# A change to a kernel

A Trainium2 kernel in raw Bass. Each change is traced through the code before it is run; then its result is given, and at the end why.

## The inputs

The reference program's inputs, by name, type and shape:

~~~text
x: float32 [32, 128, 128]
ctx_1024: float32 [32, 128, 128]
mask_BxS2_bf1: bool [32, 128]
g_xattn: float32 [2]
g_ffn: float32 [2]
L0_xattn_wq: float32 [128, 128]
L0_xattn_bq: float32 [128]
L0_xattn_wk: float32 [128, 128]
L0_xattn_bk: float32 [128]
L0_xattn_wv: float32 [128, 128]
L0_xattn_bv: float32 [128]
L0_xattn_wo: float32 [128, 128]
L0_xattn_bo: float32 [128]
L0_ffn_gate_w: float32 [128, 8]
L0_ffn_gate_b: float32 [8]
L0_ffn_w1: float32 [8, 128, 512]
L0_ffn_b1: float32 [8, 512]
L0_ffn_w2: float32 [8, 512, 128]
L0_ffn_b2: float32 [8, 128]
L1_xattn_Wq: float32 [128, 128]
L1_xattn_bq: float32 [128]
L1_xattn_Wk: float32 [128, 128]
L1_xattn_bk: float32 [128]
L1_xattn_Wv: float32 [128, 128]
L1_xattn_bv: float32 [128]
L1_xattn_Wo: float32 [128, 128]
L1_xattn_bo: float32 [128]
L1_ffn_W1: float32 [8, 128, 512]
L1_ffn_b1: float32 [8, 512]
L1_ffn_W2: float32 [8, 512, 128]
L1_ffn_b2: float32 [8, 128]
L1_ffn_Wr: float32 [128, 8]
L1_ffn_br: float32 [8]
~~~

## The kernel

This version passes the check below. Parts that the changes do not touch are left out, as marked.

~~~python
import numpy as np
from contextlib import ExitStack
import concourse.bass as bass
from concourse import mybir
from concourse.alu_op_type import AluOpType as ALU
class Group:
    def __init__(self, layer, turn, ring):
        self.layer, self.turn, self.ring = layer, turn, ring
    def at(self, k):
        r = self.ring + k
        return Group(self.layer, self.turn + r // 3, r % 3)
    @property
    def g(self):
        return self.turn * 3 + self.ring
    def count(self, n_groups):
        return self.turn * 3 + (self.ring + n_groups * self.layer)
    def laps(self, n_groups):
        return self.turn + self.layer * len(range(self.ring, n_groups, 3))
def wait(eng, sem, value):
    if isinstance(value, int) and value <= 0:
        return
    eng.wait_ge(sem, value)
def alone(eng, sem, value):
    wait(eng, sem, value)
    if not isinstance(value, int):
        eng.nop(nofuse=True)
def flamingo_kernel(nc, x, ctx_1024, mask_BxS2_bf1, g_xattn, g_ffn,
# ... lines 28 to 34 left out
    ACT = mybir.ActivationFunctionType
    AX = mybir.AxisListType.X
    NB, S, DM = x.shape
    H, DK = 16, 8
    GB = 2
    NG = NB // GB
    W = GB * S
    NP = H // 2
    PRODUCTS = [(0, 0), (0, 1), (0, 2), (1, 0), (1, 1), (2, 0)]
    NPR = len(PRODUCTS)
    RUNS = [(0, 3), (3, 2), (5, 1)]
    RP = 2 * NPR * DK
    RS = RP + 3
    RT = RS + 6
    E, F = L0_ffn_w1.shape[0], L0_ffn_w1.shape[2]
    FC = F // 128
    T = 128
    NT = NB * S // T + E - 1
    EPS = 1e-5
    SCALE = float(np.float32(1.0) / np.sqrt(np.float32(DK)))
    FILL = 1e8
# ... lines 56 to 59 left out
    with stack:
        def sb(name, shape, dt=f32):
            return stack.enter_context(nc.sbuf_tensor(name, shape, dt))
        def sem(name):
            return stack.enter_context(nc.semaphore(name))
        def row(ap):
            return ap.rearrange("(a n) -> a n", a=1)
# ... lines 67 to 79 left out
        ident = sb("ident", [128, 128])
# ... lines 81 to 85 left out
        mval = sb("mval", [NB, S])
        mparts = sb("mparts", [NB, 3, S], bf16)
        mres = sb("mres", [NB, S])
        EW = 2 * F + FC + DM
        ex = sb("ex", [128, E, EW])
        b1T = sb("b1T", [128, 2, E * FC])
        b1n = sb("b1n", [E * FC, 2, 128])
# ... lines 93 to 102 left out
        cnt_i = sb("cnt_i", [128, 2, E], i32)
        slot_f, slot = sb("slot_f", [128, NB]), sb("slot", [128, NB], u32)
        past, texp_f, texp = sb("past", [1, NT, E]), sb("texp_f", [1, NT]), sb("texp", [1, NT], i32)
        stg = [sb(f"stg{u}", [128, EW]) for u in range(2)]
        xs = [sb(f"xs{u}", [128, DM]) for u in range(2)]
        xsT = [sb(f"xsT{u}", [128, T]) for u in range(2)]
        hb = [sb(f"hb{u}", [128, FC, T]) for u in range(2)]
        hT = [sb(f"hT{u}", [128, FC, T]) for u in range(2)]
        ys = [sb(f"ys{u}", [128, DM]) for u in range(2)]
# ... lines 112 to 124 left out
        P = sb("P", [128, 2, 512])
# ... lines 126 to 129 left out
        R = sb("R", [128, GB, 128])
# ... lines 131 to 137 left out
        SB = [stack.enter_context(nc.psum_tensor(f"SB{i}", [128, 512], f32)) for i in range(2)]
        ST = [stack.enter_context(nc.psum_tensor(f"ST{i}", [128, 512], f32)) for i in range(2)]
        PV = [stack.enter_context(nc.psum_tensor(f"PV{i}", [128, 512], f32)) for i in range(2)]
        M = [stack.enter_context(nc.psum_tensor(f"M{i}", [128, 512], f32)) for i in range(2)]
        q_dram = nc.dram_tensor("q_parts", [3, 3, 2 * DK, NP * 2 * W], bf16, kind="Internal").ap()
        k_dram = nc.dram_tensor("k_parts", [3, 3, 2 * DK, NP * W], bf16, kind="Internal").ap()
        m_dram = nc.dram_tensor("mask_parts", [3, NB * S], bf16, kind="Internal").ap()
        xs_dram = nc.dram_tensor("tokens_by_expert", [NT * T, DM], f32, kind="Internal").ap()
        ys_dram = nc.dram_tensor("expert_outputs", [NT * T, DM], f32, kind="Internal").ap()
        s_ex, s_b1l, s_b1t, s_b1s, s_xz = (sem(n) for n in (
            "experts_loaded", "b1_loaded", "b1_transposed", "b1_stored", "tokens_zeroed"))
        s_ri, s_rt = sem("route_constants"), sem("route_steps")
        s_rx, s_rc, s_slot = sem("route_exp"), sem("route_counts"), sem("slots_ready")
        s_sc = sem("tokens_scattered")
        s_sg = [sem(f"stage_filled{u}") for u in range(2)]
        s_xl = [sem(f"tile_loaded{u}") for u in range(2)]
        s_ysw = [sem(f"tile_written{u}") for u in range(2)]
        s_ft, s_fte, s_f1, s_fb, s_fg, s_f2, s_fy = (sem(n) for n in (
            "tile_transposed", "tileT_stored", "hidden_done", "hidden_biased", "hidden_gelu", "expert_done", "expert_stored"))
# ... lines 157 to 186 left out
        NXZ = -(-NT * T // 1024)
        expert_ins = [(L0_ffn_w1, L0_ffn_b1, L0_ffn_w2, L0_ffn_b2), (L1_ffn_W1, L1_ffn_b1, L1_ffn_W2, L1_ffn_b2)]
        NXD = 8
        def span(gr_):
            return bass.ds(gr_.g * GB, GB) if not isinstance(gr_.g, int) else slice(gr_.g * GB, gr_.g * GB + GB)
        def one(index):
            return bass.ds(index, 1) if not isinstance(index, int) else slice(index, index + 1)
        def cols(gr_):
            return bass.ds(gr_.g * W, W) if not isinstance(gr_.g, int) else slice(gr_.g * W, gr_.g * W + W)
        def turns(layer, step):
            def parts(g):
                return {"A1": -3 <= g <= NG - 4, "A2": -2 <= g <= NG - 3, "B": -1 <= g <= NG - 2,
                        "C": 0 <= g <= NG - 1, "D": 1 <= g <= NG}
            first, rounds = 2, (NG - 5) // 3
            for g in range(-3, first):
                step(Group(layer, g // 3, g % 3), **parts(g))
            yield rounds, lambda i: [step(Group(layer, i + (first + u) // 3, (first + u) % 3), **parts(first))
                                     for u in range(3)]
            for g in range(first + 3 * rounds, NG + 1):
                step(Group(layer, g // 3, g % 3), **parts(g))
        def tile_rows(i):
            return slice(i * T, i * T + T) if isinstance(i, int) else bass.ds(i * T, T)
        def tile_laps(L, i, u):
            return L * len(range(u, NT, 2)) + (i // 2)
        def experts(eng, L, step):
            for i in range(-2, 2):
                step(L, i, i % 2, T2=True, F1=i >= -1, F2=i >= 0)
            full = (NT - 2) // 2 * 2
            with eng.Fori(1, full // 2) as h:
                for u in range(2):
                    step(L, h * 2 + u, u, T2=True, F1=True, F2=True)
            for i in range(full, NT):
                step(L, i, i % 2, T2=i + 2 < NT, F1=i + 1 < NT, F2=True)
        def attention(eng, layer, step):
            for n, body in turns(layer, step):
                with eng.Fori(0, n) as i:
                    body(i)
        block = stack.enter_context(nc.Block())
        @block.sync
        def _(sp):
# ... lines 227 to 229 left out
            for n in range(NXD):
                k = NB // NXD
                sp.dma_start(x_sb[:, n * k:(n + 1) * k, :], x[n * k:(n + 1) * k].rearrange("b s d -> s b d")).then_inc(s_x, 16)
            sp.dma_start(maskrep[:, :], mask_BxS2_bf1.rearrange("b s -> (b s)").partition_broadcast(128)).then_inc(s_mk, 16)
            sp.dma_start(mask8[:, :], mask_BxS2_bf1).then_inc(s_mk, 16)
            def expert_loads(L):
                w1, b1, w2, b2 = expert_ins[L]
                sp.dma_start(ex[:, :, 0:F], w1.rearrange("e p n -> p e n")).then_inc(s_ex, 16)
                for c in range(FC):
                    sp.dma_start(ex[:, :, F + c * DM:F + (c + 1) * DM],
                                 w2[:, c * 128:(c + 1) * 128, :].rearrange("e p n -> p e n")).then_inc(s_ex, 16)
                sp.dma_start(ex[:, :, 2 * F + FC:EW], b2.partition_broadcast(128)).then_inc(s_ex, 16)
            for L in range(2):
                sp.dma_start(b1n[:, L, :], expert_ins[L][1].rearrange("e (c p) -> (e c) p", p=128)).then_inc(s_b1l, 16)
            expert_loads(0)
# ... lines 245 to 256 left out
            def step(c, A1, A2, B, C, D):
                a, a1 = c.at(2), c.at(3)
                if A1:
                    alone(sp, s_cTp, a1.count(NG) - 2)
                    sp.dma_start(cg[a1.ring][:, :, :], ctx_1024[span(a1)].rearrange("b s d -> s b d")).then_inc(s_c[a1.ring], 16)
                if A2:
                    j, N = a.ring, a.count(NG)
                    alone(sp, s_st, (N - 3) * 8 + 8)
                    if isinstance(a.g, int) and a.g == 0:
                        sp.wait_ge(s_cst, 12)
                        sp.wait_ge(s_kz, 6)
                        sp.wait_ge(s_mpw, 16)
                        sp.wait_ge(s_dz, 48)
                        sp.wait_ge(s_xz, NXZ * 16)
                    alone(sp, s_qs, N + 1)
                    for s in range(2):
                        sp.dma_start(q_dram[j][:, s * DK:(s + 1) * DK, :].rearrange("t d (p s n) -> s (d p) t n", p=NP, s=2)[s],
                                     qp[64 * s:64 * s + 64, :, :]).then_inc(s_qw[j], 16)
                    alone(sp, s_ks, N + 1)
                    sp.dma_start(k_dram[j].rearrange("t r (p n) -> (r p) t n", p=NP), kp[:, :, :]).then_inc(s_kw[j], 16)
                    alone(sp, s_qw[j], (a.laps(NG) + 1) * 32)
                    for n, runs in RUNS:
                        t = PRODUCTS[n][0]
                        sp.dma_start(Qst[j][2 * DK * n:2 * DK * (n + runs)].rearrange("r p s b q -> r (p s b q)"),
                                     q_dram[j, t:t + 1].to_broadcast([runs, 2 * DK, NP * 2 * W])).then_inc(s_qr[j], 16)
                    alone(sp, s_kw[j], (a.laps(NG) + 1) * 16)
                    for n, runs in RUNS:
                        t = PRODUCTS[n][1]
                        sp.dma_start(Kst[j][2 * DK * n:2 * DK * (n + runs)].rearrange("r p b k -> r (p b k)"),
                                     k_dram[j, t:t + runs].rearrange("t r n -> (t r) n")).then_inc(s_kr[j], 16)
                    if a.layer == 1:
                        src = m_dram[:, cols(a)].rearrange("r (o n) -> r o n", o=1).to_broadcast([3, NP, W])
                        sp.dma_start(Kst[j][RP:RS].rearrange("r p b k -> r p (b k)"), src).then_inc(s_kr[j], 16)
            def tile_load(L, i, u):
                alone(sp, s_ft, L * NT + i - 1)
                sp.dma_start(xs[u][:, :], xs_dram[tile_rows(i), :]).then_inc(s_xl[u], 16)
            def tile_store(L, i, u):
                alone(sp, s_fy, L * NT + i + 1)
                sp.dma_start(ys_dram[tile_rows(i), :], ys[u][:, :]).then_inc(s_ysw[u], 16)
            def slot_step(L, i, u, T2, F1, F2):
                if T2:
                    tile_load(L, i + 2, u)
                if F2:
                    tile_store(L, i, u)
            for L in range(1 if stage == 0 else 2):
                attention(sp, L, step)
                if stage == 0:
                    break
                sp.wait_ge(s_sc, (L + 1) * NB * 16)
                experts(sp, L, slot_step)
                if L == 0:
                    for u in range(2):
                        sp.wait_ge(s_sg[u], len(range(u, NT, 2)))
                    expert_loads(1)
            if stage > 0:
                for g in range(NG):
# ... lines 313 to 321 left out
        def k_loads(gr_):
            plain, masked = len(RUNS) * 16, (len(RUNS) + 1) * 16
            if gr_.layer == 0:
                return (gr_.turn + 1) * plain
            return len(range(gr_.ring, NG, 3)) * plain + (gr_.turn + 1) * masked
        @block.gpsimd
        def _(pool):
# ... lines 329 to 342 left out
            def split(src, res, parts, steps, base, done):
                pool.tensor_copy(parts(0), src).then_inc(steps, 1)
                pool.wait_ge(steps, base + 1)
                pool.tensor_tensor(res, src, parts(0), ALU.subtract).then_inc(steps, 1)
                alone(pool, steps, base + 2)
                pool.tensor_copy(parts(1), res).then_inc(steps, 1)
                pool.wait_ge(steps, base + 3)
                pool.tensor_tensor(parts(2), res, parts(1), ALU.subtract).then_inc(done, 1)
            def rests(src, res, parts, rounded, rest, done, N):
                pool.wait_ge(rounded, 2 * N + 1)
                pool.tensor_tensor(res, src, parts[:, 0, :], ALU.subtract).then_inc(rest, 1)
                pool.wait_ge(rounded, 2 * N + 2)
                pool.tensor_tensor(parts[:, 2, :], res, parts[:, 1, :], ALU.subtract).then_inc(done, 1)
            def max_split(gr_, b):
                n = gr_.count(NG) * GB + b
                pool.wait_ge(s_max, gr_.count(NG) * 8 + 4 * b + 4)
                alone(pool, s_mTp, n - 1)
                split(negm[:, b, :, :], nres[:, b, :, :], lambda t: negp[:, b, :, t, :], s_ni, n * 3, s_ns)
            def rstd(stats, mv, ve, rs, s_stat, s_v, s_pw, N):
                alone(pool, s_stat, N + 1)
                pool.tensor_scalar_add(ve[:, :], mv[:, :, 1], EPS).then_inc(s_v, 1)
                pool.wait_ge(s_v, N + 1)
                pool.tensor_tensor(rs[:, :], ve[:, :], half[:, :], ALU.pow).then_inc(s_pw, 1)
            def gather(gr_, indices, N):
                j = gr_.ring
                pool.tensor_copy(ixg[j][:, :], indices).then_inc(s_ix, 1)
                alone(pool, s_ix, N + 1)
                for b in range(GB):
                    pool.indirect_dma_start(
                        out=yg[j][:, b, :], out_offset=None, in_=ys_dram[:, :],
                        in_offset=bass.IndirectOffsetOnAxis(ap=ixg[j][:, b:b + 1], axis=0)).then_inc(s_yg[j], 16)
            def step(c, A1, A2, B, C, D):
                s, a, d, a1 = c.at(1), c.at(2), c.at(-1), c.at(3)
                if A1 and a1.layer == 1:
                    gather(a1, slot[:, span(a1)], a1.g)
                if C:
                    max_split(c, 1)
                if A2:
                    N = a.count(NG)
                    rests(Qf[:, :], qres[:, :], qp, s_qi, s_qt, s_qs, N)
                    rests(Kf[:, :], kres[:, :], kp, s_ki, s_kt, s_ks, N)
                    pool.wait_ge(s_xn, N + 1)
                    pool.tensor_tensor(x_sb[:, span(a), :], x_sb[:, span(a), :],
                                       bor[:, a.layer:a.layer + 1, :].to_broadcast([128, GB, DM]), ALU.add).then_inc(s_xb, 1)
                if D:
                    rstd(st2, mv2, ve2, rs2, s_ag2, s_v2, s_pw2, d.count(NG))
                if B:
                    max_split(s, 0)
                if A1:
                    rstd(st1, mv1, ve1, rs1, s_ag1, s_v1, s_pw1, a1.count(NG))
                if D:
                    pool.wait_ge(s_xn2, d.count(NG) + 1)
                    pool.tensor_copy(xn2[:, span(d), :], xn2g[:, :, :]).then_inc(s_x2k, 1)
# ... lines 396 to 399 left out
            pool.affine_select(out=tri[:, :], in_=tri[:, :], compare_op=ALU.is_gt, fill=0.0, base=0,
                               pattern=[[1, 128]], channel_multiplier=-1).then_inc(s_ri, 1)
            pool.memset(ones[:, :], 1.0).then_inc(s_ri, 1)
            def slot_step(L, i, u, T2, F1, F2):
                if F1:
                    t = i + 1
                    e = pool.value_load(texp[0:1, one(t)], min_val=0, max_val=E - 1)
                    wait(pool, s_fy, L * NT + t - 1)
                    pool.tensor_copy(stg[1 - u][:, :], ex[:, bass.ds(e, 1), :].rearrange("p o n -> p (o n)")
                                     ).then_inc(s_sg[1 - u], 1)
            pool.wait_ge(s_wo_s, 5)
            for L in range(1 if stage == 0 else 2):
                if L == 1:
                    for u in range(2):
                        pool.wait_ge(s_ysw[u], len(range(u, NT, 2)) * 16)
                attention(pool, L, step)
                if stage == 0:
                    break
                pool.wait_ge(s_slot, L + 1)
                pool.wait_ge(s_ex, (L + 1) * 6 * 16)
                pool.wait_ge(s_b1s, L + 2)
                if L == 0:
                    pool.wait_ge(s_xz, NXZ * 16)
                else:
                    for u in range(2):
                        pool.wait_ge(s_xl[u], len(range(u, NT, 2)) * 16)
                for b in range(NB):
                    if b == 0:
                        pool.wait_ge(s_x2k, NG * (L + 1))
                    pool.indirect_dma_start(
                        out=xs_dram[:, :], out_offset=bass.IndirectOffsetOnAxis(ap=slot[:, b:b + 1], axis=0),
                        in_=xn2[:, b, :], in_offset=None).then_inc(s_sc, 16)
                experts(pool, L, slot_step)
            if stage > 0:
                for u in range(2):
                    pool.wait_ge(s_ysw[u], 2 * len(range(u, NT, 2)) * 16)
                for g in range(NG):
                    gr_ = Group(2, g // 3, g % 3)
# ... lines 438 to 441 left out
        def _(act):
            for L in range(2):
                for n in (0, 1):
                    act.dma_start(bnat[2 * L + n:2 * L + n + 1, :], row(bqkvo[L][n])).then_inc(s_bk, 16)
                act.dma_start(bvr[:, L, :], bqkvo[L][2].partition_broadcast(128)).then_inc(s_b, 16)
                act.dma_start(bor[:, L, :], bqkvo[L][3].partition_broadcast(128)).then_inc(s_b, 16)
                act.dma_start(gw[:, L, :], gates[L][0]).then_inc(s_b, 16)
                act.dma_start(gb[:, L, :], gates[L][1].partition_broadcast(128)).then_inc(s_b, 16)
# ... lines 450 to 453 left out
            def first_part(gr_, src, parts, ready, written, each, rounded):
                N = gr_.count(NG)
                act.wait_ge(ready, N + 1)
                if not (isinstance(N, int) and N == 0):
                    before = Group(0, (NG - 1) // 3, (NG - 1) % 3) if isinstance(gr_.g, int) and gr_.g == 0 else gr_.at(-1)
                    act.wait_ge(written[before.ring], (before.laps(NG) + 1) * each)
                act.activation(parts[:, 0, :], src[:, :], ACT.Copy).then_inc(rounded, 1)
            def second_part(gr_, res, parts, rest, rounded):
                act.wait_ge(rest, gr_.count(NG) + 1)
                act.activation(parts[:, 1, :], res[:, :], ACT.Copy).then_inc(rounded, 1)
            def keep_max(gr_, b):
                n = gr_.count(NG) * GB + b
                act.wait_ge(s_mTp, n + 1)
                wait(act, s_md[b], (gr_.count(NG)) * 32)
                act.activation(mT[:, b, :], M[b][0:48, 0:64].bitcast(bf16), ACT.Copy).then_inc(s_mTe, 1)
                act.wait_ge(s_mTe, n + 1)
                for s in range(2):
                    act.dma_start(Qst[gr_.ring][RS + 3 * s:RS + 3 * s + 3, :, s, b, :],
                                  mT[24 * s:24 * s + 24, b, :]).then_inc(s_md[b], 16)
            def step(c, A1, A2, B, C, D):
                s, a, d = c.at(1), c.at(2), c.at(-1)
                for n in range(8):
                    if C:
                        m = c.count(NG) * 8 + n
                        act.wait_ge(s_st, m + 1)
                        wait(act, s_pv, m - 1)
                        act.activation(P[:, n % 2, :], ST[n % 2][:, :], ACT.Exp).then_inc(s_exp, 1)
                    if n == 0 and A2:
                        act.wait_ge(s_xT, a.count(NG) + 1)
                        wait(act, s_q, a.count(NG))
                        act.activation(xT[:, :], M[0][:, 0:W], ACT.Copy).then_inc(s_xTe, 1)
                    if n == 1:
                        if C:
                            keep_max(c, 1)
                        if A2:
                            act.wait_ge(s_q, a.count(NG) + 1)
                            wait(act, s_qs, a.count(NG))
                            act.activation(Qf[:, :], M[0][:, 0:W], ACT.Identity, scale=SCALE,
                                           bias=bcol[:, 2 * a.layer:2 * a.layer + 1]).then_inc(s_qf, 1)
                            first_part(a, Qf, qp, s_qf, s_qw, 32, s_qi)
                    if n == 2 and A2:
                        act.wait_ge(s_cTp, a.count(NG) + 1)
                        wait(act, s_v, a.count(NG))
                        act.activation(cgT[:, :], M[1][:, 0:W], ACT.Copy).then_inc(s_cTe, 1)
                    if n == 2 and A2:
                        second_part(a, qres, qp, s_qt, s_qi)
                    if n == 3 and A2:
                        if a.layer == 0:
                            act.wait_ge(s_k, a.count(NG) + 1)
                            wait(act, s_ks, a.count(NG))
                            act.activation(Kf[:, :], M[0][:, 0:W], ACT.Identity, bias=bcol[:, 1:2]).then_inc(s_kf, 1)
                        first_part(a, Kf, kp, s_kf, s_kw, 16, s_ki)
                    if n == 4 and A2:
                        second_part(a, kres, kp, s_kt, s_ki)
                    if n == 5 and B:
                        keep_max(s, 0)
                    if n == 6 and D:
                        act.wait_ge(s_x2T, d.count(NG) + 1)
                        wait(act, s_lg, d.count(NG))
                        act.activation(x2T[:, :], M[1][:, 0:W], ACT.Copy).then_inc(s_x2Te, 1)
            def slot_step(L, i, u, T2, F1, F2):
                if T2:
                    n = L * NT + i + 2
                    act.wait_ge(s_ft, n + 1)
                    wait(act, s_f1, n - 1)
                    act.activation(xsT[u][:, :], M[u][:, 0:T], ACT.Copy).then_inc(s_fte, 1)
                if F1:
                    n = L * NT + i + 1
                    act.wait_ge(s_fb, n + 1)
                    wait(act, s_f2, n - 1)
                    act.activation(hT[1 - u][:, :, :], hb[1 - u][:, :, :], ACT.Gelu).then_inc(s_fg, 1)
            act.wait_ge(s_wo_s, 5)
            for L in range(1 if stage == 0 else 2):
                attention(act, L, step)
# ... lines 528 to 533 left out
        def _(dve):
# ... lines 535 to 581 left out
            def norm(gr_, b):
                n = gr_.count(NG) * GB + b
                dve.wait_ge(s_pv, gr_.count(NG) * 8 + 4 * b + 4)
                dve.reciprocal(R[:, b, :], PV[b][:, 128:256]).then_inc(s_rec, 1)
                dve.wait_ge(s_rec, n + 1)
                wait(dve, s_wo, n - 1)
                dve.tensor_tensor(cT[:, b, :], PV[b][:, 0:128], R[:, b, :], ALU.mult).then_inc(s_nrm, 1)
            def x_add(gr_, b):
                n = gr_.count(NG) * GB + b
                dve.wait_ge(s_wo, n + 1)
                dve.wait_ge(s_xb, gr_.count(NG) + 1)
                at = one(gr_.g * GB + b)
                dve.tensor_tensor(x_sb[:, at, :], x_sb[:, at, :],
                                  PV[b][:, 256:384].rearrange("p (o n) -> p o n", o=1), ALU.add).then_inc(s_xa, 1)
            def x_update(gr_, layer, N, j):
                dve.wait_ge(s_yg[j], (gr_.turn + 1 + (layer - 1) * len(range(j, NG, 3))) * GB * 16)
                for b in range(GB):
                    at = one(gr_.g * GB + b)
                    dve.scalar_tensor_tensor(x_sb[:, at, :], yg[j][:, b:b + 1, :], gate[:, at], x_sb[:, at, :],
                                             ALU.mult, ALU.add).then_inc(s_xu, 1)
            def stats(gr_, st, mv, s_stat, s_agg, s_used, N):
                alone(dve, s_used, N)
                for b in range(GB):
                    dve.bn_stats(st[:, b, :], x_sb[:, one(gr_.g * GB + b), :].rearrange("p o n -> p (o n)")).then_inc(s_stat, 1)
                for b in range(GB):
                    alone(dve, s_stat, N * GB + b + 1)
                    last = dve.bn_aggr(mv[:, b, :], st[:, b, :])
                last.then_inc(s_agg, 1)
            def normed(gr_, mv, rs, to, done):
                for b in range(GB):
                    last = dve.tensor_scalar(to(b), x_sb[:, one(gr_.g * GB + b), :], mv[:, b, 0:1], rs[:, b:b + 1],
                                             ALU.subtract, ALU.mult)
                last.then_inc(done, 1)
            def step(c, A1, A2, B, C, D):
                s, a, d, a1 = c.at(1), c.at(2), c.at(-1), c.at(3)
                for n in range(8):
# ... lines 618 to 668 left out
                    if n == 7:
                        if C:
                            x_add(c, 0)
                        if D:
                            dve.wait_ge(s_lg, d.count(NG) + 1)
                            dve.tensor_tensor(logits[:, span(d), :], M[0][:, 0:GB * E].rearrange("p (b e) -> p b e", e=E),
                                              gb[:, d.layer:d.layer + 1, :].to_broadcast([128, GB, E]), ALU.add).then_inc(s_lga, 1)
            def route(L):
                R0 = L * 16
                n = [R0]
                def then(ins):
                    n[0] += 1
                    ins.then_inc(s_rt, 1)
                    dve.wait_ge(s_rt, n[0])
                dve.wait_ge(s_b1s, L + 1)
                if L == 1:
                    for u in range(2):
                        dve.wait_ge(s_sg[u], len(range(u, NT, 2)))
                dve.tensor_copy(ex[:, :, 2 * F:2 * F + FC], b1T[:, L, :].rearrange("p (e c) -> p e c", c=FC)).then_inc(s_b1s, 1)
                dve.wait_ge(s_lga, NG * (L + 1))
                every = lambda a: a.rearrange("p (b o) -> p b o", o=1).to_broadcast([128, NB, E])
                by_e = lambda a: a.rearrange("p (e o) -> p e o", o=1).to_broadcast([128, E, NB])
# ... lines 691 to 700 left out
                then(dve.tensor_reduce(cnt[:, :], tot[:, :, :], AX, ALU.add))
                dve.tensor_scalar(cnt_i[:, 0, :], cnt[:, :], float(T - 1), None, ALU.add).then_inc(s_set, 1)
                dve.wait_ge(s_set, L * 5 + 1)
                dve.tensor_scalar(cnt_i[:, 1, :], cnt_i[:, 0, :], T.bit_length() - 1, None, ALU.arith_shift_right).then_inc(s_set, 1)
# ... lines 705 to 719 left out
                assert n[0] == R0 + 16
                dve.tensor_reduce(slot_f[:, :], pos[:, :, :].rearrange("p e b -> p b e"), AX, ALU.add).then_inc(s_sl, 1)
                dve.tensor_tensor(past[:, :, :], t_row[:, :, :],
                                  cumt[0:1, :].rearrange("p (o e) -> p o e", o=1).to_broadcast([1, NT, E]), ALU.is_ge).then_inc(s_sl, 1)
                dve.wait_ge(s_sl, L * 4 + 2)
                dve.tensor_copy(slot[:, :], slot_f[:, :]).then_inc(s_sl, 1)
                dve.tensor_reduce(texp_f[:, :], past[:, :, :], AX, ALU.add).then_inc(s_sl, 1)
                dve.wait_ge(s_sl, L * 4 + 4)
                if L == 1:
                    for u in range(2):
                        dve.wait_ge(s_sg[u], len(range(u, NT, 2)))
                dve.tensor_scalar(texp[:, :], texp_f[:, :], float(E - 1), None, ALU.min).then_inc(s_slot, 1)
                dve.wait_ge(s_rx, L + 1)
                dve.tensor_reduce(gsum[:, :], expd[:, :, :], AX, ALU.add).then_inc(s_gt, 1)
                dve.wait_ge(s_gt, L * 3 + 1)
                dve.reciprocal(gate[:, :], gsum[:, :]).then_inc(s_gt, 1)
                dve.wait_ge(s_gt, L * 3 + 2)
                dve.tensor_scalar(gate[:, :], gate[:, :], tg[:, 2 + L:3 + L], None, ALU.mult).then_inc(s_gt, 1)
                dve.wait_ge(s_gt, L * 3 + 3)
            def slot_step(L, i, u, T2, F1, F2):
                if F1:
                    n = L * NT + i + 1
                    dve.wait_ge(s_f1, n + 1)
                    wait(dve, s_fg, n - 1)
                    dve.tensor_tensor(hb[1 - u][:, :, :], SB[1 - u][:, :].rearrange("p (c t) -> p c t", c=FC),
                                      stg[1 - u][:, 2 * F:2 * F + FC].rearrange("p (c o) -> p c o", o=1).to_broadcast([128, FC, T]),
                                      ALU.add).then_inc(s_fb, 1)
                if F2:
                    n = L * NT + i
                    dve.wait_ge(s_f2, n + 1)
                    before = tile_laps(L, i, u)
                    wait(dve, s_ysw[u], before * 16)
                    dve.tensor_tensor(ys[u][:, :], ST[u][:, 0:DM], stg[u][:, 2 * F + FC:EW], ALU.add).then_inc(s_fy, 1)
            dve.wait_ge(s_ri, 2)
            dve.tensor_copy(e_row[:, :, :], e_int[:, :, :]).then_inc(s_rk, 1)
            dve.tensor_copy(t_row[:, :, :], t_int[:, :, :]).then_inc(s_rk, 1)
            dve.wait_ge(s_b1t, 1)
            dve.tensor_copy(b1T[:, :, :], M[1][:, 0:2 * E * FC].rearrange("p (l n) -> p l n", l=2)).then_inc(s_b1s, 1)
            dve.wait_ge(s_rk, 2)
            for L in range(1 if stage == 0 else 2):
                attention(dve, L, step)
                if stage == 0:
                    break
                route(L)
                experts(dve, L, slot_step)
            if stage > 0:
                for g in range(NG):
                    x_update(Group(2, g // 3, g % 3), 2, NG + g, g % 3)
        @block.tensor
        def _(pe):
            pe.wait_ge(s_id, 3)
            for m in range(8):
                if m == 0:
                    pe.wait_ge(s_w, 8 * 16)
                wait(pe, s_wte, m - 1)
                pe.transpose(M[m % 2][:, 0:128], wnat[:, m, :], ident[:, :]).then_inc(s_wtp, 1)
            pe.wait_ge(s_wte, 8)
            pe.wait_ge(s_bp, 1)
            pe.transpose(M[0][:, 0:4], bperm[:, :], ident[0:4, 0:4]).then_inc(s_bT, 1)
            pe.wait_ge(s_wo_s, 5)
            pe.wait_ge(s_cst, 12)
# ... lines 781 to 799 left out
            def shifted(gr_, n):
                m, b, k = gr_.count(NG) * 8 + n, n // 4, n % 4
                if k == 0:
                    pe.wait_ge(s_md[b], (gr_.count(NG) + 1) * 32)
                wait(pe, s_exp, m - 1)
                for e in range(2):
                    last = pe.matmul(ST[n % 2][:, 256 * e:256 * e + 256], Kst[gr_.ring][0:RT, 2 * k + e, b, :],
                                     Qst[gr_.ring][0:RT, 2 * k + e, :, b, :], start=True, stop=True)
                last.then_inc(s_st, 1)
# ... lines 809 to 822 left out
            def out_proj(gr_, b):
                pe.wait_ge(s_nrm, gr_.count(NG) * GB + b + 1)
                pe.matmul(PV[b][:, 256:384], cT[:, b, :], wT[:, 4 * gr_.layer + 3, :], start=True, stop=True).then_inc(s_wo, 1)
            def max_rows(gr_, b):
                alone(pe, s_ns, gr_.count(NG) * GB + b + 1)
                pe.transpose(M[b][0:48, 0:64].bitcast(bf16), negp[:, b, :, :, :].rearrange("q s t p -> q (s t p)"),
                             identb[:, :]).then_inc(s_mTp, 1)
            def step(c, A1, A2, B, C, D):
                s, a, d = c.at(1), c.at(2), c.at(-1)
                N = a.count(NG)
# ... lines 833 to 898 left out
                            last = pe.matmul(M[0][:, E * b:E * b + E], x2T[:, 128 * b:128 * b + 128], gw[:, d.layer, :],
                                             start=True, stop=True)
                        last.then_inc(s_lg, 1)
            def slot_step(L, i, u, T2, F1, F2):
                if T2:
                    n, t = L * NT + i + 2, i + 2
                    pe.wait_ge(s_xl[u], (tile_laps(L, t, u) + 1) * 16)
                    wait(pe, s_fte, n - 1)
                    pe.transpose(M[u][:, 0:T], xs[u][:, :], ident[:, :]).then_inc(s_ft, 1)
                if F1:
                    n, t = L * NT + i + 1, i + 1
                    pe.wait_ge(s_fte, n + 1)
                    pe.wait_ge(s_sg[1 - u], tile_laps(L, t, 1 - u) + 1)
                    wait(pe, s_fb, n - 1)
                    for c in range(FC):
                        last = pe.matmul(SB[1 - u][:, c * T:(c + 1) * T], stg[1 - u][:, c * 128:(c + 1) * 128], xsT[1 - u][:, :],
                                         start=True, stop=True)
                    last.then_inc(s_f1, 1)
                if F2:
                    n = L * NT + i
                    pe.wait_ge(s_fg, n + 1)
                    wait(pe, s_fy, n - 1)
                    for c in range(FC):
                        last = pe.matmul(ST[u][:, 0:DM], hT[u][:, c, :], stg[u][:, F + c * DM:F + (c + 1) * DM],
                                         start=(c == 0), stop=(c == FC - 1))
                    last.then_inc(s_f2, 1)
            for L in range(1 if stage == 0 else 2):
                attention(pe, L, step)
# ... lines 927 to 932 left out
                pe.matmul(PV[0][:, 256:512], ones[:, 0:128], chosen[:, :, :].rearrange("p b e -> p (b e)"),
                          start=True, stop=True).then_inc(s_rc, 1)
                pe.wait_ge(s_lga, NG * (L + 1))
                pe.wait_ge(s_x2Te, NG * (L + 1))
                experts(pe, L, slot_step)
                if L == 0:
                    pe.wait_ge(s_fy, NT)
                    pe.wait_ge(s_slot, 1)
_INS = ["x", "ctx_1024", "mask_BxS2_bf1", "g_xattn", "g_ffn",
        "L0_xattn_wq", "L0_xattn_bq", "L0_xattn_wk", "L0_xattn_bk", "L0_xattn_wv", "L0_xattn_bv", "L0_xattn_wo",
# ... lines 943 to 945 left out
def kernel(**inputs):
# ... lines 947 to 952 left out
    for name in _INS:
# ... lines 954 to 957 left out
        args.append(nc.dram_tensor(f"in_{name}_dram", a.shape, _mybir.dt.from_np(a.dtype), kind="ExternalInput").ap())
    out = nc.dram_tensor("out_0_dram", inputs["x"].shape, _mybir.dt.float32, kind="ExternalOutput").ap()
# ... lines 960 to 963 left out
~~~

## The check

Each version is built for the chip and then run in the instruction-level simulator with its race detector on. The run must end, and the outputs must be finite and agree with the reference within bounds. A version can fail by a data race, a semaphore race, a deadlock, NaN or inf, wrong values, a read of memory that it has not written, or a refusal by the build. The simulator fills memory that was never written with NaN and refuses most reads of bytes that still belong to an earlier tile. The race detector takes semaphore waits and drains, with what follows from them, as order. Queue order serves between TensorE's matmuls and transposes, except in the row-tile case below; on another engine it does not order a compute instruction's write after an earlier compute instruction's read, whatever the distance. It also counts as data races, when nothing orders them, two engines on one PSUM bank and 32-partition quadrant, reads included; two matmuls from different row tiles of one tiling mode into one bank and quadrant; and two Pool instructions in which different Q7 cores both read or both write the same 16 partitions, the cores being counted from each operand's start partition. A wait on an engine's compute instruction covers its earlier compute instructions. Most reads of SBUF or PSUM bytes last written under another tensor's name are refused, padding included.

## Change 1, to the kernel above

~~~diff
--- before.py
+++ after.py
@@ -3,6 +3,24 @@
 import concourse.bass as bass
 from concourse import mybir
 from concourse.alu_op_type import AluOpType as ALU
+class Tile:
+    def __init__(self, layer, lap, v):
+        self.layer, self.lap, self.v = layer, lap, v
+    def at(self, k):
+        v = self.v + k
+        return Tile(self.layer, self.lap + v // 4, v % 4)
+    @property
+    def i(self):
+        return self.lap * 4 + self.v
+    @property
+    def u(self):
+        return self.v % 2
+    def count(self, n_tiles):
+        return self.lap * 4 + (self.v + n_tiles * self.layer)
+    def laps2(self, n_tiles):
+        return self.lap * 2 + (self.v // 2 + self.layer * len(range(self.u, n_tiles, 2)))
+    def laps4(self, n_tiles):
+        return self.lap + self.layer * len(range(self.v, n_tiles, 4))
 class Group:
     def __init__(self, layer, turn, ring):
         self.layer, self.turn, self.ring = layer, turn, ring
@@ -86,7 +104,8 @@
         mval = sb("mval", [NB, S])
         mparts = sb("mparts", [NB, 3, S], bf16)
         mres = sb("mres", [NB, S])
-        EW = 2 * F + FC + DM
+        B1, B2, W2 = F, F + FC, F + FC + DM
+        EW = W2 + FC * DM
         ex = sb("ex", [128, E, EW])
         b1T = sb("b1T", [128, 2, E * FC])
         b1n = sb("b1n", [E * FC, 2, 128])
@@ -103,8 +122,9 @@
         cnt_i = sb("cnt_i", [128, 2, E], i32)
         slot_f, slot = sb("slot_f", [128, NB]), sb("slot", [128, NB], u32)
         past, texp_f, texp = sb("past", [1, NT, E]), sb("texp_f", [1, NT]), sb("texp", [1, NT], i32)
-        stg = [sb(f"stg{u}", [128, EW]) for u in range(2)]
-        xs = [sb(f"xs{u}", [128, DM]) for u in range(2)]
+        XR = 4
+        stg = [sb(f"stg{u}", [128, W2]) for u in range(2)]
+        xs = [sb(f"xs{v}", [128, DM]) for v in range(XR)]
         xsT = [sb(f"xsT{u}", [128, T]) for u in range(2)]
         hb = [sb(f"hb{u}", [128, FC, T]) for u in range(2)]
         hT = [sb(f"hT{u}", [128, FC, T]) for u in range(2)]
@@ -149,8 +169,8 @@
         s_ri, s_rt = sem("route_constants"), sem("route_steps")
         s_rx, s_rc, s_slot = sem("route_exp"), sem("route_counts"), sem("slots_ready")
         s_sc = sem("tokens_scattered")
-        s_sg = [sem(f"stage_filled{u}") for u in range(2)]
-        s_xl = [sem(f"tile_loaded{u}") for u in range(2)]
+        s_sg = sem("stage_filled")
+        s_xl = [sem(f"tile_loaded{v}") for v in range(XR)]
         s_ysw = [sem(f"tile_written{u}") for u in range(2)]
         s_ft, s_fte, s_f1, s_fb, s_fg, s_f2, s_fy = (sem(n) for n in (
             "tile_transposed", "tileT_stored", "hidden_done", "hidden_biased", "hidden_gelu", "expert_done", "expert_stored"))
@@ -204,19 +224,17 @@
                                      for u in range(3)]
             for g in range(first + 3 * rounds, NG + 1):
                 step(Group(layer, g // 3, g % 3), **parts(g))
-        def tile_rows(i):
-            return slice(i * T, i * T + T) if isinstance(i, int) else bass.ds(i * T, T)
-        def tile_laps(L, i, u):
-            return L * len(range(u, NT, 2)) + (i // 2)
+        def rows(t):
+            return slice(t.i * T, t.i * T + T) if isinstance(t.i, int) else bass.ds(t.i * T, T)
         def experts(eng, L, step):
             for i in range(-2, 2):
-                step(L, i, i % 2, T2=True, F1=i >= -1, F2=i >= 0)
-            full = (NT - 2) // 2 * 2
-            with eng.Fori(1, full // 2) as h:
-                for u in range(2):
-                    step(L, h * 2 + u, u, T2=True, F1=True, F2=True)
-            for i in range(full, NT):
-                step(L, i, i % 2, T2=i + 2 < NT, F1=i + 1 < NT, F2=True)
+                step(Tile(L, i // 4, i % 4), T2=True, F1=i >= -1, F2=i >= 0)
+            rounds = (NT - 4) // 4
+            with eng.Fori(0, rounds) as h:
+                for u in range(2, 6):
+                    step(Tile(L, h + u // 4, u % 4), T2=True, F1=True, F2=True)
+            for i in range(2 + 4 * rounds, NT):
+                step(Tile(L, i // 4, i % 4), T2=i + 2 < NT, F1=i + 1 < NT, F2=True)
         def attention(eng, layer, step):
             for n, body in turns(layer, step):
                 with eng.Fori(0, n) as i:
@@ -236,9 +254,9 @@
                 w1, b1, w2, b2 = expert_ins[L]
                 sp.dma_start(ex[:, :, 0:F], w1.rearrange("e p n -> p e n")).then_inc(s_ex, 16)
                 for c in range(FC):
-                    sp.dma_start(ex[:, :, F + c * DM:F + (c + 1) * DM],
+                    sp.dma_start(ex[:, :, W2 + c * DM:W2 + (c + 1) * DM],
                                  w2[:, c * 128:(c + 1) * 128, :].rearrange("e p n -> p e n")).then_inc(s_ex, 16)
-                sp.dma_start(ex[:, :, 2 * F + FC:EW], b2.partition_broadcast(128)).then_inc(s_ex, 16)
+                sp.dma_start(ex[:, :, B2:W2], b2.partition_broadcast(128)).then_inc(s_ex, 16)
             for L in range(2):
                 sp.dma_start(b1n[:, L, :], expert_ins[L][1].rearrange("e (c p) -> (e c) p", p=128)).then_inc(s_b1l, 16)
             expert_loads(0)
@@ -287,17 +305,18 @@
                     if a.layer == 1:
                         src = m_dram[:, cols(a)].rearrange("r (o n) -> r o n", o=1).to_broadcast([3, NP, W])
                         sp.dma_start(Kst[j][RP:RS].rearrange("r p b k -> r p (b k)"), src).then_inc(s_kr[j], 16)
-            def tile_load(L, i, u):
-                alone(sp, s_ft, L * NT + i - 1)
-                sp.dma_start(xs[u][:, :], xs_dram[tile_rows(i), :]).then_inc(s_xl[u], 16)
-            def tile_store(L, i, u):
-                alone(sp, s_fy, L * NT + i + 1)
-                sp.dma_start(ys_dram[tile_rows(i), :], ys[u][:, :]).then_inc(s_ysw[u], 16)
-            def slot_step(L, i, u, T2, F1, F2):
-                if T2:
-                    tile_load(L, i + 2, u)
+            def tile_load(t):
+                alone(sp, s_ft, t.count(NT) - 3)
+                sp.dma_start(xs[t.v][:, :], xs_dram[rows(t), :]).then_inc(s_xl[t.v], 16)
+            def slot_step(t, T2, F1, F2):
+                if isinstance(t.i, int) and t.i == -2:
+                    for k in range(2, 4):
+                        tile_load(t.at(k))
+                if not isinstance(t.i, int) or t.i + 4 < NT:
+                    tile_load(t.at(4))
                 if F2:
-                    tile_store(L, i, u)
+                    alone(sp, s_fy, t.count(NT) + 1)
+                    sp.dma_start(ys_dram[rows(t), :], ys[t.u][:, :]).then_inc(s_ysw[t.u], 16)
             for L in range(1 if stage == 0 else 2):
                 attention(sp, L, step)
                 if stage == 0:
@@ -305,8 +324,8 @@
                 sp.wait_ge(s_sc, (L + 1) * NB * 16)
                 experts(sp, L, slot_step)
                 if L == 0:
-                    for u in range(2):
-                        sp.wait_ge(s_sg[u], len(range(u, NT, 2)))
+                    sp.wait_ge(s_sg, NT)
+                    sp.wait_ge(s_f2, NT)
                     expert_loads(1)
             if stage > 0:
                 for g in range(NG):
@@ -400,13 +419,6 @@
             pool.affine_select(out=tri[:, :], in_=tri[:, :], compare_op=ALU.is_gt, fill=0.0, base=0,
                                pattern=[[1, 128]], channel_multiplier=-1).then_inc(s_ri, 1)
             pool.memset(ones[:, :], 1.0).then_inc(s_ri, 1)
-            def slot_step(L, i, u, T2, F1, F2):
-                if F1:
-                    t = i + 1
-                    e = pool.value_load(texp[0:1, one(t)], min_val=0, max_val=E - 1)
-                    wait(pool, s_fy, L * NT + t - 1)
-                    pool.tensor_copy(stg[1 - u][:, :], ex[:, bass.ds(e, 1), :].rearrange("p o n -> p (o n)")
-                                     ).then_inc(s_sg[1 - u], 1)
             pool.wait_ge(s_wo_s, 5)
             for L in range(1 if stage == 0 else 2):
                 if L == 1:
@@ -416,20 +428,17 @@
                 if stage == 0:
                     break
                 pool.wait_ge(s_slot, L + 1)
-                pool.wait_ge(s_ex, (L + 1) * 6 * 16)
-                pool.wait_ge(s_b1s, L + 2)
                 if L == 0:
                     pool.wait_ge(s_xz, NXZ * 16)
                 else:
-                    for u in range(2):
-                        pool.wait_ge(s_xl[u], len(range(u, NT, 2)) * 16)
+                    for v in range(XR):
+                        pool.wait_ge(s_xl[v], len(range(v, NT, XR)) * 16)
                 for b in range(NB):
                     if b == 0:
                         pool.wait_ge(s_x2k, NG * (L + 1))
                     pool.indirect_dma_start(
                         out=xs_dram[:, :], out_offset=bass.IndirectOffsetOnAxis(ap=slot[:, b:b + 1], axis=0),
                         in_=xn2[:, b, :], in_offset=None).then_inc(s_sc, 16)
-                experts(pool, L, slot_step)
             if stage > 0:
                 for u in range(2):
                     pool.wait_ge(s_ysw[u], 2 * len(range(u, NT, 2)) * 16)
@@ -511,17 +520,19 @@
                         act.wait_ge(s_x2T, d.count(NG) + 1)
                         wait(act, s_lg, d.count(NG))
                         act.activation(x2T[:, :], M[1][:, 0:W], ACT.Copy).then_inc(s_x2Te, 1)
-            def slot_step(L, i, u, T2, F1, F2):
+            def slot_step(t, T2, F1, F2):
                 if T2:
-                    n = L * NT + i + 2
+                    t2 = t.at(2)
+                    n = t2.count(NT)
                     act.wait_ge(s_ft, n + 1)
                     wait(act, s_f1, n - 1)
-                    act.activation(xsT[u][:, :], M[u][:, 0:T], ACT.Copy).then_inc(s_fte, 1)
+                    act.activation(xsT[t2.u][:, :], M[t2.u][:, 0:T], ACT.Copy).then_inc(s_fte, 1)
                 if F1:
-                    n = L * NT + i + 1
+                    t1 = t.at(1)
+                    n = t1.count(NT)
                     act.wait_ge(s_fb, n + 1)
                     wait(act, s_f2, n - 1)
-                    act.activation(hT[1 - u][:, :, :], hb[1 - u][:, :, :], ACT.Gelu).then_inc(s_fg, 1)
+                    act.activation(hT[t1.u][:, :, :], hb[t1.u][:, :, :], ACT.Gelu).then_inc(s_fg, 1)
             act.wait_ge(s_wo_s, 5)
             for L in range(1 if stage == 0 else 2):
                 attention(act, L, step)
@@ -682,9 +693,8 @@
                     dve.wait_ge(s_rt, n[0])
                 dve.wait_ge(s_b1s, L + 1)
                 if L == 1:
-                    for u in range(2):
-                        dve.wait_ge(s_sg[u], len(range(u, NT, 2)))
-                dve.tensor_copy(ex[:, :, 2 * F:2 * F + FC], b1T[:, L, :].rearrange("p (e c) -> p e c", c=FC)).then_inc(s_b1s, 1)
+                    dve.wait_ge(s_sg, NT)
+                dve.tensor_copy(ex[:, :, B1:B2], b1T[:, L, :].rearrange("p (e c) -> p e c", c=FC)).then_inc(s_b1s, 1)
                 dve.wait_ge(s_lga, NG * (L + 1))
                 every = lambda a: a.rearrange("p (b o) -> p b o", o=1).to_broadcast([128, NB, E])
                 by_e = lambda a: a.rearrange("p (e o) -> p e o", o=1).to_broadcast([128, E, NB])
@@ -726,8 +736,8 @@
                 dve.tensor_reduce(texp_f[:, :], past[:, :, :], AX, ALU.add).then_inc(s_sl, 1)
                 dve.wait_ge(s_sl, L * 4 + 4)
                 if L == 1:
-                    for u in range(2):
-                        dve.wait_ge(s_sg[u], len(range(u, NT, 2)))
+                    dve.wait_ge(s_sg, NT)
+                    dve.wait_ge(s_f2, NT)
                 dve.tensor_scalar(texp[:, :], texp_f[:, :], float(E - 1), None, ALU.min).then_inc(s_slot, 1)
                 dve.wait_ge(s_rx, L + 1)
                 dve.tensor_reduce(gsum[:, :], expd[:, :, :], AX, ALU.add).then_inc(s_gt, 1)
@@ -736,20 +746,26 @@
                 dve.wait_ge(s_gt, L * 3 + 2)
                 dve.tensor_scalar(gate[:, :], gate[:, :], tg[:, 2 + L:3 + L], None, ALU.mult).then_inc(s_gt, 1)
                 dve.wait_ge(s_gt, L * 3 + 3)
-            def slot_step(L, i, u, T2, F1, F2):
+            def slot_step(t, T2, F1, F2):
+                if T2:
+                    t2 = t.at(2)
+                    e = dve.value_load(texp[0:1, one(t2.i)], min_val=0, max_val=E - 1)
+                    wait(dve, s_f1, t2.count(NT) - 1)
+                    wait(dve, s_fy, t2.count(NT) - 1)
+                    dve.tensor_copy(stg[t2.u][:, :], ex[:, bass.ds(e, 1), 0:W2].rearrange("p o n -> p (o n)")).then_inc(s_sg, 1)
                 if F1:
-                    n = L * NT + i + 1
+                    t1 = t.at(1)
+                    n = t1.count(NT)
                     dve.wait_ge(s_f1, n + 1)
                     wait(dve, s_fg, n - 1)
-                    dve.tensor_tensor(hb[1 - u][:, :, :], SB[1 - u][:, :].rearrange("p (c t) -> p c t", c=FC),
-                                      stg[1 - u][:, 2 * F:2 * F + FC].rearrange("p (c o) -> p c o", o=1).to_broadcast([128, FC, T]),
+                    dve.tensor_tensor(hb[t1.u][:, :, :], SB[t1.u][:, :].rearrange("p (c t) -> p c t", c=FC),
+                                      stg[t1.u][:, B1:B2].rearrange("p (c o) -> p c o", o=1).to_broadcast([128, FC, T]),
                                       ALU.add).then_inc(s_fb, 1)
                 if F2:
-                    n = L * NT + i
+                    n = t.count(NT)
                     dve.wait_ge(s_f2, n + 1)
-                    before = tile_laps(L, i, u)
-                    wait(dve, s_ysw[u], before * 16)
-                    dve.tensor_tensor(ys[u][:, :], ST[u][:, 0:DM], stg[u][:, 2 * F + FC:EW], ALU.add).then_inc(s_fy, 1)
+                    wait(dve, s_ysw[t.u], t.laps2(NT) * 16)
+                    dve.tensor_tensor(ys[t.u][:, :], ST[t.u][:, 0:DM], stg[t.u][:, B2:W2], ALU.add).then_inc(s_fy, 1)
             dve.wait_ge(s_ri, 2)
             dve.tensor_copy(e_row[:, :, :], e_int[:, :, :]).then_inc(s_rk, 1)
             dve.tensor_copy(t_row[:, :, :], t_int[:, :, :]).then_inc(s_rk, 1)
@@ -761,6 +777,8 @@
                 if stage == 0:
                     break
                 route(L)
+                dve.wait_ge(s_ex, (L + 1) * 6 * 16)
+                dve.wait_ge(s_b1s, L + 2)
                 experts(dve, L, slot_step)
             if stage > 0:
                 for g in range(NG):
@@ -899,27 +917,31 @@
                             last = pe.matmul(M[0][:, E * b:E * b + E], x2T[:, 128 * b:128 * b + 128], gw[:, d.layer, :],
                                              start=True, stop=True)
                         last.then_inc(s_lg, 1)
-            def slot_step(L, i, u, T2, F1, F2):
+            def slot_step(t, T2, F1, F2):
                 if T2:
-                    n, t = L * NT + i + 2, i + 2
-                    pe.wait_ge(s_xl[u], (tile_laps(L, t, u) + 1) * 16)
+                    t2 = t.at(2)
+                    n = t2.count(NT)
+                    pe.wait_ge(s_xl[t2.v], (t2.laps4(NT) + 1) * 16)
                     wait(pe, s_fte, n - 1)
-                    pe.transpose(M[u][:, 0:T], xs[u][:, :], ident[:, :]).then_inc(s_ft, 1)
+                    pe.transpose(M[t2.u][:, 0:T], xs[t2.v][:, :], ident[:, :]).then_inc(s_ft, 1)
                 if F1:
-                    n, t = L * NT + i + 1, i + 1
+                    t1 = t.at(1)
+                    n = t1.count(NT)
                     pe.wait_ge(s_fte, n + 1)
-                    pe.wait_ge(s_sg[1 - u], tile_laps(L, t, 1 - u) + 1)
+                    pe.wait_ge(s_sg, n + 1)
                     wait(pe, s_fb, n - 1)
                     for c in range(FC):
-                        last = pe.matmul(SB[1 - u][:, c * T:(c + 1) * T], stg[1 - u][:, c * 128:(c + 1) * 128], xsT[1 - u][:, :],
+                        last = pe.matmul(SB[t1.u][:, c * T:(c + 1) * T], stg[t1.u][:, c * 128:(c + 1) * 128], xsT[t1.u][:, :],
                                          start=True, stop=True)
                     last.then_inc(s_f1, 1)
                 if F2:
-                    n = L * NT + i
+                    n = t.count(NT)
+                    e = pe.value_load(texp[0:1, one(t.i)], min_val=0, max_val=E - 1)
                     pe.wait_ge(s_fg, n + 1)
                     wait(pe, s_fy, n - 1)
                     for c in range(FC):
-                        last = pe.matmul(ST[u][:, 0:DM], hT[u][:, c, :], stg[u][:, F + c * DM:F + (c + 1) * DM],
+                        last = pe.matmul(ST[t.u][:, 0:DM], hT[t.u][:, c, :],
+                                         ex[:, bass.ds(e, 1), W2 + c * DM:W2 + (c + 1) * DM].rearrange("p o n -> p (o n)"),
                                          start=(c == 0), stop=(c == FC - 1))
                     last.then_inc(s_f2, 1)
             for L in range(1 if stage == 0 else 2):
@@ -934,6 +956,8 @@
                           start=True, stop=True).then_inc(s_rc, 1)
                 pe.wait_ge(s_lga, NG * (L + 1))
                 pe.wait_ge(s_x2Te, NG * (L + 1))
+                pe.wait_ge(s_slot, L + 1)
+                pe.wait_ge(s_ex, (L + 1) * 6 * 16)
                 experts(pe, L, slot_step)
                 if L == 0:
                     pe.wait_ge(s_fy, NT)
~~~

### Trace

1. The diff, hunk by hunk.
- `Tile(layer, lap, v)` is new: index `lap*4+v`, parity `u`, counts `count`, `laps2`, `laps4`.
- `EW` is relaid: w1 in 0:F, b1 in B1:B2, b2 in B2:W2, w2 in W2:EW.
- `stg` shrinks to W2 columns; `xs` grows to four buffers.
- `s_sg` becomes one semaphore; `s_xl` becomes four.
- `experts` loops over four tiles per trip from `Fori(0, rounds)`.
- `expert_loads` writes the new columns.
- sync: `tile_load` runs four tiles ahead of the step, and `expert_loads(1)` waits for `s_sg` and `s_f2` at NT.
- gpsimd: `slot_step` and its two waits on `s_ex` and `s_b1s` go.
- scalar: the same work with new indices.
- vector: `route` waits change, the copy into `stg` arrives as a T2 part of `slot_step`, and the `s_ex` and `s_b1s` waits arrive before `experts`.
- tensor: waits on `s_slot` and `s_ex`, a `value_load` in F2, and w2 read straight from `ex`.

2. Sizes. The wait `(L + 1) * 6 * 16` on `s_ex` matches 1 + FC + 1 loads, so FC = 4 and F = 512. `DM` is 128. Old EW = 1156 columns; new W2 = 644 and EW = 1156, so `ex` is unchanged. `stg` loses 2*512*4 = 4096 B per partition, and `xs` gains 2*512 = 1024 B. Space shrinks.
`PV[0][:, 256:512]` receives `(b e)`, so NB*E = 256. With NB = 32 and E = 8, as an example, NT = 39.

3. Loop bounds for NT = 39. The prologue covers i = -2..1. `rounds = 35 // 4 = 8`, so the loop covers i = 2..33 and the tail 34..38. The last loop load is tile 37, below 39. NB = 64, E = 4 gives NT = 67, rounds 15, last loop i = 61 and load 65, also inside.
For i = -2, `Tile(L, -1, 2)` gives i = -2 and u = 0, and `at(2)` gives lap 0, v 0. The arithmetic holds.

4. Do the `xs` loads respect the four buffers? Step -2 loads tiles 0, 1 and 2; step -1 loads 3; step 0 loads 4. Tile 4 waits for `s_ft >= 4 - 3 = 1`, so tile 0 has left `xs[0]`. A middle one, tile 20, waits for 17, which means tile 16 is transposed.
In layer 1, tile 0 waits for 39 - 3 = 36, yet `xs[0]` was last used by tile 36, which needs 37. The bare count is short. `sp.wait_ge(s_f2, NT)` before `expert_loads(1)` closes it: that count comes from the last TensorE matmul, later than every layer-0 transpose.
PE waits `(laps4 + 1) * 16`: tile 4 needs 32 on `s_xl[0]`, and only one load per semaphore is in flight. This agrees with the Trainium skill's DMA page, which asks for one semaphore per in-flight slot.

5. Who writes `ex` before its new reader? Columns W2:EW come from the sync loads, and PE waits `s_ex` at 96 and then 192, the full counts. Layer-1 loads start only after `s_f2 >= NT`, so PE's direct reads are finished. Columns B1:B2 are written by DVE after `s_sg >= NT`, disjoint from the w2 part that PE may still read. DVE waits `s_b1s` at L+2 before copying. Closed.

6. Is `texp` ordered with the new `value_load`s? PE waits `s_slot >= L + 1`. DVE has no wait on `s_slot`, but its `dve.wait_ge(s_gt, L * 3 + 3)` concerns a later DVE instruction and covers the `texp` write. Before the layer-1 overwrite, DVE waits `s_sg >= NT` and `s_f2 >= NT`, which cover both readers' loads.

7. Is the moving operand `ex[:, bass.ds(e, 1), W2 + ...]` legal? It is [128, 128] fp32 in SBUF; output `ST[t.u][:, 0:DM]` stays within one bank. Four matmuls accumulate with `start=(c == 0)`. Its partitions come from dim 0. Nothing objectionable.

8. Is `stg` released before being refilled? The DVE copy for t2 carries
`wait(dve, s_f1, t2.count(NT) - 1)` and `wait(dve, s_fy, t2.count(NT) - 1)`.
Readers of tile t2 - 2 are PE's F1, DVE's F1 add with b1, and DVE's F2 add with b2. The last posts `s_fy`. So no overwrite comes early. Can the second wait be met, though, given where it stands?

9. The DVE stream in layer 0, by hand. Each step issues T2, then F1, then F2.
- Step -2: t2 = 0. Wait values are -1, skipped. Copy; `s_sg` = 1.
- Step -1: t2 = 1. Values are 0, skipped. Copy; `s_sg` = 2. F1 for tile 0 waits `s_f1 >= 1` and posts `s_fb` = 1.
- Step 0: t2 = 2. Waits become `s_f1 >= 1`, already met, and `s_fy >= 1`.
The only printed increment of `s_fy` is the DVE add `dve.tensor_tensor(ys[t.u]...).then_inc(s_fy, 1)` in F2. For tile 0 it stands later in this same step 0, behind the blocked wait. Until then `s_fy` is 0.

10. Could another engine release it? PE can do F1 for tile 1, since `s_sg` = 2 and `s_fb >= 0` is skipped. ACT computes the gelu of tile 0, and PE's F2 for tile 0 sets `s_f2` = 1. None of that posts `s_fy`. Sync waits in its F2 for `s_fy >= 1` before storing tile 0. PE stops at F2 of tile 1 for `s_fg >= 2`, which needs `s_fb` = 2 from DVE's F1 of step 0, again behind the wait. All queues stall.
Omitted DVE lines cannot supply the count either: an extra increment would have broken the exact counts `s_fy >= i + 1` behind the `ys` stores.

11. Was the same count sound before? The old gpsimd copy waited `s_fy` at t - 1 with t = i + 1, on a separate queue from the poster. Moved to DVE, and a step earlier for its tile, the wait now asks for i + 1 from the very queue it holds. The `s_f1` wait has no such problem, as PE posts it.

12. Remaining places. ACT's indices map one for one onto the old ones. `laps2` gives i // 2 plus the layer's share, as before. Gpsimd's `s_xl` waits sum to each ring's full loads. Partly omitted code (kernel, route, step) does not bear on the block.

13. Weighing. The steps give no earlier race or unwritten read, and the attention phase is untouched. The self-wait on `s_fy` at step 0 of layer 0 is certain on every schedule: DVE would wait for its own later instruction. The forecast is a deadlock.

Verdict before the run: it deadlocks (chance of passing: 2 in 100).

### Result

The version deadlocked.

~~~text
DeadlockException: Deadlock detected!
simulate(): machine quiescent with 6 timeline(s) still parked — deadlock:
  Core 0: DVE waits for an instruction of its own.
  The program has branches, so an instruction said to be still to come may never run.
  Core 0: DVE is stuck at I-12519 (FusedRegOps, just before kernel.py:755): expert_stored (Sem124) is 0 and must be >= 1. DVE I-5344 (TensorTensor, kernel.py:768) would add 1, but comes 3 instructions after this wait, on the same engine; 21 more instructions would add to it.
  Core 0: ACT is stuck at I-3329 (Activation, kernel.py:535): hidden_biased (Sem121) is 1 and must be >= 2. DVE I-5342 (TensorTensor, kernel.py:761) would add 1, but comes 2 instructions after I-12519, where DVE is stuck; 20 more instructions would add to it.
  Core 0: PL is stuck at I-1638 (EventSemaphore, just before kernel.py:387): tile_written0 (Sem116) is 0 and must be >= 320. SP I-346 (DMACopy, kernel.py:319) would add 16, but SP is stuck at it; 11 more instructions would add to it.
  Core 0: SP is stuck at I-346 (DMACopy, kernel.py:319): expert_stored (Sem124) is 0 and must be >= 1. DVE I-5344 (TensorTensor, kernel.py:768) would add 1, but comes 3 instructions after I-12519, where DVE is stuck; 21 more instructions would add to it.
  Core 0: PE is stuck at I-9200 (EventSemaphore, just before kernel.py:934): stage_filled (Sem111) is 2 and must be >= 3. DVE I-5334 (TensorCopy, kernel.py:755) would add 1, but comes 1 instruction after I-12519, where DVE is stuck; 19 more instructions would add to it.
~~~

## Trying a fix

Step 9 found this fault. The message's `expert_stored` is `s_fy`, 0 where DVE needs 1, before the copy into `stg` for tile 2; tile 0's F2 add stands 3 instructions later. The repair tried here puts that add before the copy and keeps both waits.

~~~diff
--- before.py
+++ after.py
@@ -748,10 +748,4 @@
                 dve.wait_ge(s_gt, L * 3 + 3)
             def slot_step(t, T2, F1, F2):
-                if T2:
-                    t2 = t.at(2)
-                    e = dve.value_load(texp[0:1, one(t2.i)], min_val=0, max_val=E - 1)
-                    wait(dve, s_f1, t2.count(NT) - 1)
-                    wait(dve, s_fy, t2.count(NT) - 1)
-                    dve.tensor_copy(stg[t2.u][:, :], ex[:, bass.ds(e, 1), 0:W2].rearrange("p o n -> p (o n)")).then_inc(s_sg, 1)
                 if F1:
                     t1 = t.at(1)
@@ -767,4 +761,10 @@
                     wait(dve, s_ysw[t.u], t.laps2(NT) * 16)
                     dve.tensor_tensor(ys[t.u][:, :], ST[t.u][:, 0:DM], stg[t.u][:, B2:W2], ALU.add).then_inc(s_fy, 1)
+                if T2:
+                    t2 = t.at(2)
+                    e = dve.value_load(texp[0:1, one(t2.i)], min_val=0, max_val=E - 1)
+                    wait(dve, s_f1, t2.count(NT) - 1)
+                    wait(dve, s_fy, t2.count(NT) - 1)
+                    dve.tensor_copy(stg[t2.u][:, :], ex[:, bass.ds(e, 1), 0:W2].rearrange("p o n -> p (o n)")).then_inc(s_sg, 1)
             dve.wait_ge(s_ri, 2)
             dve.tensor_copy(e_row[:, :, :], e_int[:, :, :]).then_inc(s_rk, 1)
~~~

In step t the add for tile t now posts `s_fy` = t + 1 before the copy for t + 2 waits for it. TensorE's F1 for t + 1 uses the copy from step t - 1, so no new cycle arises. Counts and space stay the same. The remaining risk is a race or a wrong value that the early deadlock hid, perhaps in layer 1 or in the reads of `ex`. Chance of passing: 86 in 100.

The patched version passed the check.

The run confirms that filling `stg` after F2's add ends the deadlock and that no second fault shows; it says nothing of a chip, where the patched version was not run. The patch cures the fault and keeps both waits and the fill two tiles ahead. It gives up only the chance for tile t + 2's fill to stand before F1 and F2 in the DVE queue, which two `stg` buffers did not allow anyway.

## Why change 1 failed

The deciding rule comes from the code and the message: a queue cannot pass its own wait for a later increment. Before the change the `stg` copy stood on the Pool queue, one tile ahead, and asked `s_fy` only for i, a count that DVE posts in step i - 1 on its own queue. A chip would likely hang too (not run); the Trainium skill's page on debugging hangs names unsatisfiable semaphore waits as a cause.

The trace in hindsight. The forecast was right, and for the real cause. Steps 9 and 11 decided it: at step 0 DVE asks for `s_fy >= 1`, which its own F2 posts later. Step 10 is false in one place: "PE stops at F2 of tile 1 for `s_fg >= 2`". In PE's step 1, F1 of tile 2 comes first and waits `s_sg >= n + 1` = 3 with the count at 2, as the message says. The stall stands regardless. The message's 320 is 20 * 16, which fits the example NT = 39 of step 2 and rules out 67, whose count would be 34 * 16 = 544. Step 10 also touched on omitted DVE lines; the message, with the count still 0, settles that doubt. The patched version's pass agrees with step 8: both waits stay, and the fill finds its buffer released.

To carry over. When a buffer fill moves onto the engine that also posts the buffer's release, compare the awaited count with what that queue has posted before the wait; prefetching two tiles ahead into two buffers, ahead of the release in the same step, asks for a release still to come.
